# Feed-forward phase on VectorE: low-half split of the hidden tile made one slot later, layer-norm steps for the next group moved to earlier slots

A Trainium2 kernel in raw Bass, reviewed for correctness before it was run.

## The reference

~~~python
import numpy as np
import jax
import jax.numpy as jnp
def _softmax(x, axis=-1):
    return jax.nn.softmax(x, axis=axis)
def _gelu(x):
    return jax.nn.gelu(x, approximate=True)
def _silu(x):
    return jax.nn.silu(x)
def _sigmoid(x):
    return jax.nn.sigmoid(x)
def _layernorm(x, axis=-1, eps=1e-05):
    m = jnp.mean(x, axis=axis, keepdims=True)
    v = jnp.var(x, axis=axis, keepdims=True)
    return (x - m) / jnp.sqrt(v + eps)
def _scatter_add(tgt, idx, src, axis=0):
    return tgt.at[idx].add(src)
def _segment_sum(src, seg, n):
    return jax.ops.segment_sum(src, seg, n)
kernel_name = 'mk_decoder_preln_d1_seqx_r4_f8b758'
def setup_inputs(seed: int=0):
    np.random.seed(seed)
    _w = jnp.asarray
    def _rec_inputs():
        import jax
        import jax.numpy as jnp
        _rk = jax.random.key(seed)
        x = -0.0002928 + 1 * jax.random.normal(jax.random.fold_in(_rk, 1), (16, 128, 256), jnp.float32)
        _lenS = 128 - jax.random.randint(jax.random.fold_in(_rk, 7), (16,), 0, max(1, 128 // 4) + 1, jnp.int32)
        _lenS2 = 128 - jax.random.randint(jax.random.fold_in(_rk, 8), (16,), 0, max(1, 128 // 4) + 1, jnp.int32)
        _ctx_512P = jax.random.normal(jax.random.fold_in(_rk, 11), (16, 16, 128), jnp.float32)
        _ctx_512c = jax.random.dirichlet(jax.random.fold_in(_rk, 511), 0.3 * jnp.ones((16,), jnp.float32), (16, 128))
        _ctx_512t = jnp.einsum('bsk,bkd->bsd', _ctx_512c, _ctx_512P)
        _ctx_512t = _ctx_512t * jax.lax.rsqrt(jnp.mean(jnp.square(_ctx_512t)) + 1e-12) * 0.953939
        ctx_512 = -1.52775e-05 + 0.999936 * (_ctx_512t + 0.3 * jax.random.normal(jax.random.fold_in(_rk, 611), (16, 128, 128), jnp.float32))
        return (x, ctx_512)
    x, ctx_512 = _rec_inputs()
    def _L0_attn_setup():
        import jax, jax.numpy as jnp
        import numpy as np
        CLIP_VAL = 8
        FRACTION_BITS = 12
        SCALE = float(2 ** FRACTION_BITS)
        EPS = 1.0 / SCALE
        HEADS = 16
        DIM_HEAD = 64
        def make_fxp(x):
            c = CLIP_VAL - EPS
            x = jnp.clip(x, -c, c)
            return jnp.trunc(x * SCALE) / SCALE
        key = jax.random.key(seed)
        k1, k2, k3, k4 = jax.random.split(key, 4)
        B, N, D = (4, 512, 256)
        inner = HEADS * DIM_HEAD
        x = jax.random.normal(k1, (B, N, D), dtype=jnp.float32)
        w_qkv = jax.random.normal(k2, (3 * inner, D), dtype=jnp.float32) * D ** (-0.5)
        w_proj = jax.random.normal(k3, (D, inner), dtype=jnp.float32) * inner ** (-0.5)
        b_proj = jax.random.normal(k4, (D,), dtype=jnp.float32) * 0.01
        return {'x': x, 'w_qkv': w_qkv, 'w_proj': w_proj, 'b_proj': b_proj}
    _L0_attn_all = _L0_attn_setup()
    _L0_attn_in = {k: v for k, v in _L0_attn_all.items() if k in ('w_qkv', 'w_proj', 'b_proj')}
    del _L0_attn_all
    def _L0_xattn_setup():
        import jax, jax.numpy as jnp
        import numpy as np
        NUM_HEADS = 16
        HEAD_DIM = 64
        Q_DIM = 256
        KV_DIM = 128
        INNER = NUM_HEADS * HEAD_DIM
        key = jax.random.key(seed)
        ks = jax.random.split(key, 7)
        B, N, M = (32, 128, 512)
        q = jax.random.normal(ks[0], (B, N, Q_DIM), dtype=jnp.float32)
        kv = jax.random.normal(ks[1], (B, M, KV_DIM), dtype=jnp.float32)
        Wq = jax.random.normal(ks[2], (Q_DIM, INNER), dtype=jnp.float32) / np.sqrt(Q_DIM)
        Wk = jax.random.normal(ks[3], (KV_DIM, INNER), dtype=jnp.float32) / np.sqrt(KV_DIM)
        Wv = jax.random.normal(ks[4], (KV_DIM, INNER), dtype=jnp.float32) / np.sqrt(KV_DIM)
        Wo = jax.random.normal(ks[5], (INNER, Q_DIM), dtype=jnp.float32) / np.sqrt(INNER)
        bo = jax.random.normal(ks[6], (Q_DIM,), dtype=jnp.float32) * 0.01
        return {'q': q, 'kv': kv, 'Wq': Wq, 'Wk': Wk, 'Wv': Wv, 'Wo': Wo, 'bo': bo}
    _L0_xattn_all = _L0_xattn_setup()
    _L0_xattn_in = {k: v for k, v in _L0_xattn_all.items() if k in ('Wq', 'Wk', 'Wv', 'Wo', 'bo')}
    del _L0_xattn_all
    def _L0_ffn_setup():
        import jax, jax.numpy as jnp
        import numpy as np
        D_MODEL, D_FF, NUM_EXPERTS, RANK, TOP_K = (256, 1024, 8, 16, 2)
        B, S = (8, 512)
        def _expert_ffn(h, wi_w, wo_w, A, Bm):
            inter = jnp.einsum('bsd,fd->bsf', h, wi_w)
            lora = jnp.einsum('bsr,fr->bsf', jnp.einsum('bsd,rd->bsr', h, A), Bm)
            inter = jax.nn.relu(inter + lora)
            return jnp.einsum('bsf,df->bsd', inter, wo_w)
        key = jax.random.key(seed)
        ks = jax.random.split(key, 8)
        hidden_states = jax.random.normal(ks[0], (B, S, D_MODEL), dtype=jnp.float32)
        wi_w = jax.random.normal(ks[1], (D_FF, D_MODEL), dtype=jnp.float32) * (1.0 / np.sqrt(D_MODEL))
        wo_w = jax.random.normal(ks[2], (D_MODEL, D_FF), dtype=jnp.float32) * (1.0 / np.sqrt(D_FF))
        lora_As = jax.random.uniform(ks[3], (NUM_EXPERTS, RANK, D_MODEL), dtype=jnp.float32, minval=-1.0, maxval=1.0) / np.sqrt(D_MODEL)
        lora_Bs = jax.random.normal(ks[4], (NUM_EXPERTS, D_FF, RANK), dtype=jnp.float32) * 0.02
        top_k_indices = jnp.arange(TOP_K, dtype=jnp.int32)
        top_k_values = jax.random.uniform(ks[5], (TOP_K,), dtype=jnp.float32)
        return {'hidden_states': hidden_states, 'wi_w': wi_w, 'wo_w': wo_w, 'lora_As': lora_As, 'lora_Bs': lora_Bs, 'top_k_indices': top_k_indices, 'top_k_values': top_k_values}
    _L0_ffn_all = _L0_ffn_setup()
    _L0_ffn_in = {k: v for k, v in _L0_ffn_all.items() if k in ('wi_w', 'wo_w', 'lora_As', 'lora_Bs', 'top_k_indices', 'top_k_values')}
    del _L0_ffn_all
    return {'x': x, 'ctx_512': ctx_512, 'L0_attn_w_qkv': _L0_attn_in['w_qkv'], 'L0_attn_w_proj': _L0_attn_in['w_proj'], 'L0_attn_b_proj': _L0_attn_in['b_proj'], 'L0_xattn_Wq': _L0_xattn_in['Wq'], 'L0_xattn_Wk': _L0_xattn_in['Wk'], 'L0_xattn_Wv': _L0_xattn_in['Wv'], 'L0_xattn_Wo': _L0_xattn_in['Wo'], 'L0_xattn_bo': _L0_xattn_in['bo'], 'L0_ffn_wi_w': _L0_ffn_in['wi_w'], 'L0_ffn_wo_w': _L0_ffn_in['wo_w'], 'L0_ffn_lora_As': _L0_ffn_in['lora_As'], 'L0_ffn_lora_Bs': _L0_ffn_in['lora_Bs'], 'L0_ffn_top_k_indices': _L0_ffn_in['top_k_indices'], 'L0_ffn_top_k_values': _L0_ffn_in['top_k_values']}
def reference(x, ctx_512, L0_attn_w_qkv, L0_attn_w_proj, L0_attn_b_proj, L0_xattn_Wq, L0_xattn_Wk, L0_xattn_Wv, L0_xattn_Wo, L0_xattn_bo, L0_ffn_wi_w, L0_ffn_wo_w, L0_ffn_lora_As, L0_ffn_lora_Bs, L0_ffn_top_k_indices, L0_ffn_top_k_values):
    import jax
    import jax.numpy as jnp
    def _L0_attn_ref(x, w_qkv, w_proj, b_proj):
        import jax, jax.numpy as jnp
        import numpy as np
        CLIP_VAL = 8
        FRACTION_BITS = 12
        SCALE = float(2 ** FRACTION_BITS)
        EPS = 1.0 / SCALE
        HEADS = 16
        DIM_HEAD = 64
        def make_fxp(x):
            c = CLIP_VAL - EPS
            x = jnp.clip(x, -c, c)
            return jnp.trunc(x * SCALE) / SCALE
        B, N, D = x.shape
        h, d = (HEADS, DIM_HEAD)
        scale = d ** (-0.5)
        qkv = jnp.einsum('bnd,ed->bne', x, w_qkv)
        q, k, v = jnp.split(qkv, 3, axis=-1)
        tohd = lambda t: t.reshape(B, N, h, d).transpose(0, 2, 1, 3)
        q, k, v = (make_fxp(tohd(q)), make_fxp(tohd(k)), make_fxp(tohd(v)))
        dots = make_fxp(jnp.einsum('bhnd,bhmd->bhnm', q, k) * scale)
        attn = make_fxp(jax.nn.softmax(dots, axis=-1))
        attn = make_fxp(attn)
        out = make_fxp(jnp.einsum('bhnm,bhmd->bhnd', attn, v))
        out = out.transpose(0, 2, 1, 3).reshape(B, N, h * d)
        out = make_fxp(jnp.einsum('bne,de->bnd', out, w_proj) + b_proj)
        out = make_fxp(out)
        return out
    def _L0_xattn_ref(q, kv, Wq, Wk, Wv, Wo, bo):
        import jax, jax.numpy as jnp
        import numpy as np
        NUM_HEADS = 16
        HEAD_DIM = 64
        Q_DIM = 256
        KV_DIM = 128
        INNER = NUM_HEADS * HEAD_DIM
        B, N, _ = q.shape
        M = kv.shape[1]
        scale = HEAD_DIM ** (-0.5)
        qh = (q @ Wq).reshape(B, N, NUM_HEADS, HEAD_DIM).transpose(0, 2, 1, 3)
        kh = (kv @ Wk).reshape(B, M, NUM_HEADS, HEAD_DIM).transpose(0, 2, 1, 3)
        vh = (kv @ Wv).reshape(B, M, NUM_HEADS, HEAD_DIM).transpose(0, 2, 1, 3)
        scores = jnp.einsum('bhnd,bhmd->bhnm', qh, kh) * scale
        attn = jax.nn.softmax(scores, axis=-1)
        out = jnp.einsum('bhnm,bhmd->bhnd', attn, vh)
        out = out.transpose(0, 2, 1, 3).reshape(B, N, INNER)
        return out @ Wo + bo
    def _L0_ffn_ref(hidden_states, wi_w, wo_w, lora_As, lora_Bs, top_k_indices, top_k_values):
        import jax, jax.numpy as jnp
        import numpy as np
        D_MODEL, D_FF, NUM_EXPERTS, RANK, TOP_K = (256, 1024, 8, 16, 2)
        B, S = (8, 512)
        def _expert_ffn(h, wi_w, wo_w, A, Bm):
            inter = jnp.einsum('bsd,fd->bsf', h, wi_w)
            lora = jnp.einsum('bsr,fr->bsf', jnp.einsum('bsd,rd->bsr', h, A), Bm)
            inter = jax.nn.relu(inter + lora)
            return jnp.einsum('bsf,df->bsd', inter, wo_w)
        out = jnp.zeros_like(hidden_states)
        for k in range(top_k_values.shape[0]):
            A = jnp.take(lora_As, top_k_indices[k], axis=0)
            Bm = jnp.take(lora_Bs, top_k_indices[k], axis=0)
            out = out + top_k_values[k] * _expert_ffn(hidden_states, wi_w, wo_w, A, Bm)
        return out
    x = x + _L0_attn_ref(_layernorm(x, axis=-1), L0_attn_w_qkv, L0_attn_w_proj, L0_attn_b_proj)
    x = x + _L0_xattn_ref(_layernorm(x, axis=-1), ctx_512, L0_xattn_Wq, L0_xattn_Wk, L0_xattn_Wv, L0_xattn_Wo, L0_xattn_bo)
    x = x + _L0_ffn_ref(_layernorm(x, axis=-1), L0_ffn_wi_w, L0_ffn_wo_w, L0_ffn_lora_As, L0_ffn_lora_Bs, L0_ffn_top_k_indices, L0_ffn_top_k_values)
    return x
_drawn_inputs = setup_inputs
def setup_inputs(seed=0):
    import zlib
    import numpy as np
    out = dict(_drawn_inputs(seed))
    spreads = {}
    factors = {'L0_attn_b_proj': 7.223,
     'L0_xattn_bo': 6.913,
     'L0_ffn_lora_As': 2.825,
     'L0_ffn_lora_Bs': 2.81,
     'L0_ffn_top_k_values': 8.0}
    for name, (base, spread) in spreads.items():
        noise = np.random.default_rng([zlib.crc32(name.encode()), seed]).standard_normal(out[name].shape)
        drawn = base * np.exp(spread * noise) if base else spread * noise
        out[name] = jnp.asarray(drawn.astype(out[name].dtype))
    for name, factor in factors.items():
        out[name] = (out[name] * factor).astype(out[name].dtype)
    return out
~~~

## The kernel before

This version passed the check below.

Parts that the change does not touch are left out, as marked.

~~~python
import numpy as np
import concourse.bass as bass
from concourse import mybir
from concourse.alu_op_type import AluOpType as ALU
F32 = mybir.dt.float32
F32R = mybir.dt.float32r
BF16 = mybir.dt.bfloat16
I16 = mybir.dt.int16
I32 = mybir.dt.int32
ACT = mybir.ActivationFunctionType
AX = mybir.AxisListType.X
P = 128
B, NT, D = 16, 128, 256
H, DH = 16, 64
E = H * DH
F = 1024
CTX = 128
RANK = 16
GB = 4
G = B // GB
TOK = GB * NT
KD = D // P
NP = H // 2
NF = F // P
FIX = 4096.0
GROW = 1.0 + 2.0 ** -22
LOW = -(8.0 * FIX - 1.0)
EPS = 1e-5
# ... lines 29 to 40 left out
BLOCKS = block_index(8)
def build(nc, x, ctx, w_qkv, w_proj, b_proj, Wq, Wk, Wv, Wo, bo, wi_w, wo_w, lora_As, lora_Bs,
# ... lines 43 to 101 left out
    p_f, _, nxt = place("p_f", [P, 8, NT], F32, at=nxt)
    wi_raw, _, nxt = place("wi_raw", [P, NF, D], F32, at=nxt)
    wd_raw, _, nxt = place("wd_raw", [P, KD, F], F32, at=nxt)
    lb_raw, _, nxt = place("lb_raw", [P, NF, 2, RANK], F32, at=nxt)
    lb1, _, nxt = place("lb1", [P, NF, 3, 2, RANK], F32, at=nxt)
    lb2, _, nxt = place("lb2", [P, NF, 3, 2, RANK], F32, at=nxt)
    la_raw, _, nxt = place("la_raw", [2 * RANK, D], F32, at=nxt)
    idx_sb, _, nxt = place("idx_sb", [1, 2], I32, at=nxt)
    hid0, _, nxt = place("hid0", [P, 2, TOK], F32, at=nxt)
    relu1, _, nxt = place("relu1", [P, TOK], F32, at=nxt)
    hid, _, nxt = place("hid", [P, TOK], F32, at=nxt)
    lowT, _, nxt = place("lowT", [96, TOK], F32R, at=nxt)
    assert nxt <= region_a + 4 * KD * 3 * E * 2
# ... lines 115 to 120 left out
    assert nxt <= region_b
    tile_hi, tile_lo = (oT_hi, oT2_hi), (oT_lo, oT2_lo)
    wiT_hi, _, nxt = place("wiT_hi", [P, KD, F], F32R, at=region_b)
    wiT_lo, _, nxt = place("wiT_lo", [P, KD, F], F32R, at=nxt)
    wdT_hi, _, nxt = place("wdT_hi", [P, NF, D], F32R, at=nxt)
    wdT_lo, _, nxt = place("wdT_lo", [P, NF, D], F32R, at=nxt)
    assert nxt <= region_b + 4 * 8 * E
    assert mem["at"] <= nc.sbuf_usable_end, mem["at"] - nc.sbuf_usable_end
    banks = [nc.alloc_psum_tensor(f"bank{i}", [P, 512], F32) for i in range(8)]
# ... lines 130 to 139 left out
    def sem(name):
        names.append(name)
        return nc.alloc_semaphore(name)
# ... lines 143 to 154 left out
    c_t, c_thi, c_tlo, c_u, c_u2 = (sem(n) for n in ("c_t", "c_thi", "c_tlo", "c_u", "c_u2"))
    c_g0, c_r1, c_g, c_ghi, c_glo, c_dn, c_x = (sem(n) for n in ("c_g0", "c_r1", "c_g", "c_ghi", "c_glo", "c_dn", "c_x"))
    g_const, g_rstd = sem("g_const"), sem("g_rstd")
    w_T, w_hi, w_lo = sem("w_T"), sem("w_hi"), sem("w_lo")
    idb = sem("idb")
    ln_bn, ln_mv, ln_xn, ln_T, ln_hi, ln_lo = (sem(n) for n in ("ln_bn", "ln_mv", "ln_xn", "ln_T", "ln_hi", "ln_lo"))
    g_veps = sem("g_veps")
    a_blk, a_sgn, a_ri, a_fx = sem("a_blk"), sem("a_sgn"), sem("a_ri"), sem("a_fx")
# ... lines 163 to 170 left out
    PREP = []
# ... lines 172 to 177 left out
    B_CHUNKS = [(Wq.rearrange("(t p) e -> p t e", p=P)[:, i, :], wq_hi[:, i, :], wq_lo[:, i, :]) for i in range(KD)]
# ... lines 179 to 181 left out
    C_PREP = [("la", 0, None)] + [("up", t, kt) for t in (0, 4) for kt in range(KD)]
    C_PREP += [("lb1", t, None) for t in (0, 4)] + [("lb2", t, None) for t in (0, 4)]
    C_PREP += [("down", t, None) for t in range(0, NF, 2)]
    C_BANKS = [banks[(2, 4, 5)[n % 3] if n < 9 else (6, 7, 3, 6)[n - 9]] for n in range(len(C_PREP))]
    C_PARTS = [range(0, 6), range(6, 9), range(9, len(C_PREP))]
    with nc.Block() as block:
# ... lines 188 to 226 left out
        def _(pool):
# ... lines 228 to 258 left out
            for s in range(NP):
# ... lines 260 to 262 left out
                if 1 <= s < 1 + len(B_CHUNKS):
                    _, hi, lo = B_CHUNKS[s - 1]
                    raw = raw_b[:, :] if len(hi.shape) == 2 else raw_b[:, :].rearrange("p (a d) -> p a d", d=hi.shape[2])
                    pool.wait_ge(ld_raw, 16 * s)
                    nc.gpsimd.tensor_tensor(lo, raw, hi.bitcast(F32), ALU.subtract).then_inc(wb_lo, 1)
            with pool.Fori(1, G) as g:
                for s in range(NP):
# ... lines 270 to 300 left out
        def _(pe):
# ... lines 302 to 323 left out
            def normed_T(n, prev_reads):
                wait(pe, ln_xn, n + 1)
                prev_reads()
                for kt in range(KD):
                    for b in range(GB):
                        last = pe.transpose(proj_ps[kt][:, b * P:(b + 1) * P], xn[:, b, kt * P:(kt + 1) * P],
                                            ident[:, :])
                    last.then_inc(ln_T, 1)
            def a_block(g, m, w0, moving_tokens):
                if m < 2:
# ... lines 334 to 578 left out
            def c_slot(g, s, first=False, drain=False):
                n = NF * g + s
                def up():
                    wait(pe, c_r1, n - 3)
# ... lines 583 to 590 left out
                if not drain and s > 0:
                    up()
                if s == NF - 1:
                    normed_T(2 * G + g + 1, lambda: wait(pe, c_tlo, g + 1))
                if not (first and s < 1) and not (drain and s >= 1):
                    p = (s - 1) % NF
                    wait(pe, c_g0, n)
                    pe.matmul(up_ps[p % 4][:, :], lb2T[:, p * P:(p + 1) * P], lowT[:, :], start=False, stop=True,
                              skip_group_check=True).then_inc(c_u2, 1)
                if not (first and s < 3):
                    p = (s - 3) % NF
                    wait(pe, c_glo, n - 2)
                    if p == 0 and first:
                        wait(pe, b_z, 2 * G)
                    elif p == 0:
                        wait(pe, c_x, 2 * g)
                    for b in range(GB):
                        last = split3(y_ps[b // 2][:, (b % 2) * D:(b % 2 + 1) * D],
                                      [t[p % 2][:, b * P:(b + 1) * P] for t in (tile_hi, tile_lo)],
                                      [w[:, p, :] for w in (wdT_hi, wdT_lo)], p == 0 and b % 2 == 0, p == NF - 1,
                                      skip_group_check=True)
                    last.then_inc(c_dn, 1)
                if s == 0 and not drain:
# ... lines 614 to 623 left out
                    up()
            for s in range(NF):
                c_slot(0, s, first=True)
            with pe.Fori(1, G) as g:
                for s in range(NF):
                    c_slot(g, s)
            for s in range(3):
                c_slot(G, s, drain=True)
        @block.scalar
        def _(act):
# ... lines 634 to 638 left out
            def xnT_high(n):
                for kt in range(KD):
                    wait(act, ln_T, 2 * n + kt + 1)
                    nc.scalar.copy(xnT_hi[:, kt, :], proj_ps[kt][:, :]).then_inc(ln_hi, 1)
            def sign_of(g, m):
# ... lines 644 to 761 left out
            def c_slot(g, s, first=False, drain=False):
                n = NF * g + s
                if s == NF - 1:
                    xnT_high(2 * G + g + 1)
                if not (first and s < 1) and not (drain and s >= 1):
                    p = (s - 1) % NF
                    wait(act, c_u2, n)
                    wait(act, c_g, n - 1)
# ... lines 770 to 773 left out
                    wait(act, c_dn, n - 2)
                    nc.scalar.copy(tile_hi[p % 2][:, :], hid[:, :]).then_inc(c_ghi, 1)
                if s == 0 and not drain:
                    wait(act, c_t, g + 1)
                    nc.scalar.copy(lowT[:, :], low_ps[0:96, :]).then_inc(c_thi, 1)
                    if first:
                        c_weights(C_PARTS[2])
            for s in range(NF):
                c_slot(0, s, first=True)
            with act.Fori(1, G) as g:
                for s in range(NF):
                    c_slot(g, s)
            c_slot(G, 0, drain=True)
        @block.vector
        def _(dve):
            V = nc.vector
            def norm_stats(n, g, batches=range(GB)):
                for b in batches:
                    i = V.bn_stats(bn_st[:, b, :], x_sb[:, bass.ds(g * GB + b, 1), :].rearrange("p a d -> p (a d)"))
# ... lines 793 to 797 left out
            def norm_moments():
                for b in range(GB):
                    i = V.bn_aggr(mv[:, b, :], bn_st[:, b, :])
                i.then_inc(ln_mv, 1)
            def norm_apply(n, g, T_count, batches=range(GB)):
                wait(dve, T_count[0], T_count[1])
                wait(dve, g_rstd, n + 1)
                for b in batches:
                    i = V.tensor_scalar(xn[:, b, :], x_sb[:, bass.ds(g * GB + b, 1), :].rearrange("p a d -> p (a d)"),
                                        mv[:, b, 0:1], rstd[:, b:b + 1], ALU.subtract, ALU.mult)
                if GB - 1 in batches:
                    i.then_inc(ln_xn, 1)
            dve.wait_ge(ld_x0, 16)
            norm_stats(0, 0)
            dve.wait_ge(ln_bn, 1)
            norm_moments()
            norm_apply(0, 0, (ln_T, 0))
            dve.wait_ge(g_const, 4)
            V.tensor_copy(ident_b[:, :], ident[:, :]).then_inc(idb, 1)
            for n, (what, t, kt) in enumerate(PREP):
# ... lines 818 to 822 left out
                V.scalar_tensor_tensor(lo, banks[n % 8][:, :], FIX * GROW if what == "qkv" else 1.0,
                                       hi.bitcast(F32), ALU.mult, ALU.subtract).then_inc(w_lo, 1)
            dve.wait_ge(ld_b, 16)
            dve.wait_ge(ld_xr, 48)
            V.tensor_scalar(bias_a[:, :], bias_a[:, :], FIX, None, ALU.mult).then_inc(idb, 1)
            def xnT_low(n):
                for kt in range(KD):
                    wait(dve, ln_hi, 2 * n + kt + 1)
                    V.tensor_tensor(xnT_lo[:, kt, :], proj_ps[kt][:, :], xnT_hi[:, kt, :].bitcast(F32),
                                    ALU.subtract).then_inc(ln_lo, 1)
            def fix_blocks(g, m, dsts, scales):
                for i in range(2):
# ... lines 835 to 845 left out
            def a_out(n):
# ... lines 847 to 849 left out
                V.scalar_tensor_tensor(oi[:, :], o_ps[:, :], GROW, near0[:, 0, :], ALU.mult,
                                       ALU.subtract).then_inc(a_oi, 1)
            def a_recip(n):
                wait(dve, a_e, 2 * n + 2)
                wait(dve, a_p, n)
                V.reciprocal(rsum[:, :], sums[:, :]).then_inc(a_rs, 1)
            def a_low(n):
                wait(dve, a_ohi, n + 1)
                V.tensor_tensor(oT_lo[:, :], oi[:, :], oT_hi[:, :].bitcast(F32), ALU.subtract).then_inc(a_olo, 1)
            def y_out(g):
                wait(dve, a_pj, NP * g)
                dve.wait_ge(wb_lo, len(B_CHUNKS))
                bias = bias_a[:, :].rearrange("p (a d) -> p a d", a=1).broadcast_to([P, 2, D])
                for j in range(2):
                    V.tensor_tensor(raw_b[:, j * TOK:(j + 1) * TOK].rearrange("p (a d) -> p a d", a=2),
                                    y_ps[j][:, :].rearrange("p (a d) -> p a d", a=2), bias, ALU.add).then_inc(a_z, 1)
            def fix_y(g, j, part):
                z, near = raw_b[:, j * TOK:(j + 1) * TOK], near0[:, j, :]
                count = 2 * (g - 1) + j + 1
                if part == 0:
                    wait(dve, a_z, count)
                    V.tensor_scalar(near, z, 0.5, -0.5, ALU.min, ALU.max).then_inc(a_zn, 1)
                    wait(dve, a_zn, count)
                    wait(dve, a_zf, count - 1)
                    V.scalar_tensor_tensor(zi[:, :], z, GROW, near, ALU.mult, ALU.subtract).then_inc(a_zi, 1)
                else:
                    wait(dve, a_zi, count)
                    V.tensor_scalar(z, zi[:, :], LOW, 1.0 / FIX, ALU.max, ALU.mult).then_inc(a_zf, 1)
                    wait(dve, a_zf, count)
                    if j == 1:
                        wait(dve, a_x, 2 * g - 1)
                    add_rows(g - 1, j, z, a_x)
            def between_groups(g, s, first, drain):
                if s == 1 and not drain:
                    norm_stats(g + 1, (g + 1) % G)
                if s == 2 and not drain:
                    norm_moments()
                if not first:
                    for slot, j, part in ((3, 0, 0), (4, 0, 1), (6, 1, 0), (7, 1, 1)):
                        if s == slot or drain and s == 2:
                            fix_y(g, j, part)
                if s in (3, 5) and not drain:
                    norm_apply(g + 1, (g + 1) % G, (ln_T, 2 * g + 2), (0, 1) if s == 3 else (2, 3))
            def a_slot(g, s, first=False, drain=False):
                n = NP * g + s
                base = block_index(s)
                lag2 = not (first and s < 2) and not (drain and s >= 2)
                if not drain:
                    if s == 2:
                        wait(dve, ln_bn, g + 2)
                    qk(g, s, n)
                if lag2:
                    a_out(n - 2)
                if not (first and s == 0):
                    a_recip(n - 1)
                if not drain and s < 4:
                    if s == 0 and not first:
                        wait(dve, a_av, NP * g - 4)
                    if s == 2:
                        wait(dve, a_av, NP * g)
                    fix_blocks(g, base + 2, [v_sb[:, j % 4, 512 * (j // 4):512 * (j // 4) + 512]
                                             for j in (2 * s, 2 * s + 1)], (1.0, 1.0))
                if s == 2 and not first:
                    y_out(g)
                if lag2:
                    a_low(n - 2)
                if s == NP - 1:
                    xnT_low(g + 1)
                if not drain:
                    for i in range(2):
                        wait(dve, a_y, 2 * n + i + 1)
                        V.tensor_scalar(near0[:, i, :], y_sb[:, i, :], 0.5, -0.5, ALU.min, ALU.max).then_inc(a_near, 1)
                    for i in range(2):
                        wait(dve, a_near, 2 * n + i + 1)
                        V.scalar_tensor_tensor(si[:, i, :], y_sb[:, i, :], GROW, near0[:, i, :], ALU.mult,
                                               ALU.subtract).then_inc(a_si, 1)
                    for i in range(2):
                        wait(dve, a_si, 2 * n + i + 1)
                        V.tensor_scalar(si[:, i, :], si[:, i, :], LOW, None, ALU.max).then_inc(a_clip, 1)
                between_groups(g, s, first, drain)
            xnT_low(0)
            for s in range(NP):
                a_slot(0, s, first=True)
            with dve.Fori(1, G) as g:
                for s in range(NP):
                    a_slot(g, s)
            dve.wait_ge(ld_bb, 16)
            def b_v_rows(g, s, i):
                j = 2 * s + i
                wait(dve, b_blk, BLOCKS * g + block_index(s) + 2 + 2 * i)
                V.tensor_copy(v_sb[:, j % 4, 512 * (j // 4):512 * (j // 4) + 512], one_ps[:, :]).then_inc(b_v, 1)
            def b_k_rows(g, s):
                n = NP * g + s
                if isinstance(n, int) and n < 2:
                    wait(dve, a_S, 2 * (NP * G + s) - 2)
                wait(dve, b_S, 2 * n - 2)
                wait(dve, b_blk, BLOCKS * g + block_index(s) + (3 if s < 4 else 2))
                V.tensor_copy(k_sb[:, s % 2, :], one_ps[:, :]).then_inc(b_k, 1)
            def b_slot(g, s, first=False, drain=False):
                n = NP * g + s
                lag2 = not (first and s < 2) and not (drain and s >= 2)
                if not drain:
                    if s == 0:
                        wait(dve, b_chi, g + 1)
                        V.tensor_tensor(cT_lo[:, :], one_ps[:, :], cT_hi[:, :].bitcast(F32), ALU.subtract).then_inc(b_clo, 1)
                    if s == 4:
                        wait(dve, ln_bn, G + g + 2)
                if first:
                    for slot, j, part in ((3, 0, 0), (4, 0, 1), (5, 1, 0), (6, 1, 1)):
                        if s == slot:
                            fix_y(G, j, part)
                if (not (first and s == 0)) and not (drain and s >= 1):
                    for hh in range(2):
                        wait(dve, b_S, 2 * n - 1 + hh)
                        half = slice(GB * hh, GB * hh + GB)
                        V.reduce_max(mx[:, half], s_ps[hh][:, :].rearrange("p (a t) -> p a t", a=GB), AX).then_inc(b_mx, 1)
                    for hh in range(2):
                        half = slice(GB * hh, GB * hh + GB)
                        wait(dve, b_mx, 2 * n - 1 + hh)
                        V.tensor_scalar(neg_max[:, half], mx[:, half], -DH ** -0.5, None, ALU.mult).then_inc(b_nm, 1)
                if lag2:
                    wait(dve, b_T, n - 1)
                    if first and s == 2:
                        wait(dve, a_av, NP * G)
                    wait(dve, b_av, n - 2)
                    for hh in range(2):
                        i = V.tensor_copy(aT_sb[:, GB * hh:GB * hh + GB, :].rearrange("p a t -> p (a t)"),
                                          pT_ps[hh][:, :])
                    i.then_inc(b_pT, 1)
                if s == 4 and not drain:
                    norm_moments()
                if not drain:
                    av, count = (a_av, NP * G) if first else (b_av, NP * g)
                    if s == 0:
                        wait(dve, av, count - 4)
                    if s == 2:
                        wait(dve, av, count)
                    if s < 4:
                        b_v_rows(g, s, 0)
                    b_k_rows(g, s)
                if first and s < 2:
                    a_out(NP * G + s - 2)
                if first and s == 0:
                    a_recip(NP * G - 1)
                if first and s == 2:
                    y_out(G)
                if (not (first and s == 0)) and not (drain and s >= 1):
                    wait(dve, b_e, n)
                    if first and s == 1:
                        wait(dve, a_p, NP * G)
                    wait(dve, b_p, n - 1)
                    V.reciprocal(rsum[:, :], sums[:, :]).then_inc(b_rs, 1)
                if not drain and s < 4:
                    b_v_rows(g, s, 1)
                if first and s < 2:
                    a_low(NP * G + s - 2)
                if lag2:
                    wait(dve, b_ohi, n - 1)
                    V.tensor_tensor(oT_lo[:, :], o_ps[:, :], oT_hi[:, :].bitcast(F32), ALU.subtract).then_inc(b_olo, 1)
                if s == 2 and not first:
                    wait(dve, b_pj, NP * g)
                    bias = bias_b[:, :].rearrange("p (a d) -> p a d", a=1).broadcast_to([P, 2, D])
                    for j in range(2):
                        V.tensor_tensor(near0[:, j, :].rearrange("p (a d) -> p a d", a=2),
                                        y_ps[j][:, :].rearrange("p (a d) -> p a d", a=2), bias, ALU.add).then_inc(b_z, 1)
                if not first:
                    for j in range(2):
                        if s == 4 + j or drain and s == 2:
                            wait(dve, b_z, 2 * g)
                            if j == 1:
                                wait(dve, b_x, 2 * g - 1)
                            add_rows(g - 1, j, near0[:, j, :], b_x)
                if not drain and s in (1, 3):
                    norm_stats(G + g + 1, (g + 1) % G, (0, 1) if s == 1 else (2, 3))
                if not drain and s in (5, 6):
                    norm_apply(G + g + 1, (g + 1) % G, (ln_T, 2 * (G + g) + 2), (0, 1) if s == 5 else (2, 3))
                if first and s == 7:
                    wait(dve, a_x, 2 * G)
                if s == NP - 1:
                    xnT_low(G + g + 1)
            for s in range(NP):
                b_slot(0, s, first=True)
            with dve.Fori(1, G) as g:
                for s in range(NP):
                    b_slot(g, s)
            dve.wait_ge(ld_top, 16)
            def c_weights(part):
                for n in part:
                    what, t, kt = C_PREP[n]
                    dve.wait_ge(cw_hi, n + 1)
                    bank = C_BANKS[n]
                    if what == "up":
                        i = V.tensor_tensor(wiT_lo[:, kt, t * P:t * P + 512], bank[:, :],
                                            wiT_hi[:, kt, t * P:t * P + 512].bitcast(F32), ALU.subtract)
                    elif what == "down":
                        lo, hi = (w[:, t:t + 2, :].rearrange("p a d -> p (a d)") for w in (wdT_lo, wdT_hi))
                        i = V.tensor_tensor(lo, bank[:, :], hi.bitcast(F32), ALU.subtract)
                    elif what in ("lb1", "lb2"):
                        third = (lb1T if what == "lb1" else lb2T)[64:96, t * P:t * P + 512]
                        i = V.tensor_tensor(third, bank[64:96, :], third.bitcast(F32), ALU.subtract)
                    else:
                        for j in range(4):
                            i = V.tensor_tensor(laT_lo[:, :, 32 * j:32 * j + 32],
                                                bank[:, 0:64].rearrange("p (k r) -> p k r", k=KD),
                                                laT_hi[:, :, 32 * j:32 * j + 32].bitcast(F32), ALU.subtract)
                    i.then_inc(cw_lo, 1)
            for s in range(2):
                b_slot(G, s, drain=True)
                c_weights(C_PARTS[s])
            def c_slot(g, s, first=False, drain=False):
                n = NF * g + s
                if not drain:
                    if s == 4:
                        wait(dve, ln_bn, 2 * G + g + 2)
                    if s > 0:
                        c_expert0(g, s, n)
                    if s == 4:
                        norm_moments()
                if s == NF - 1:
                    xnT_low(2 * G + g + 1)
                if not (first and s < 1) and not (drain and s >= 1):
                    p = (s - 1) % NF
                    wait(dve, c_r1, n)
                    wait(dve, c_glo, n - 1)
                    V.scalar_tensor_tensor(hid[:, :], relu1[:, :], top_sb[:, 1:2], hid0[:, p % 2, :], ALU.mult,
                                           ALU.add).then_inc(c_g, 1)
                    wait(dve, c_ghi, n)
                    V.tensor_tensor(tile_lo[p % 2][:, :], hid[:, :], tile_hi[p % 2][:, :].bitcast(F32),
                                    ALU.subtract).then_inc(c_glo, 1)
                if not drain and s == 0:
                    wait(dve, c_thi, g + 1)
                    V.tensor_tensor(lowT[32:64, :], low_ps[32:64, :], lowT[32:64, :].bitcast(F32),
                                    ALU.subtract).then_inc(c_tlo, 1)
                    if first:
                        c_weights(C_PARTS[2])
                    c_expert0(g, s, n)
                    if first:
                        b_slot(G, 2, drain=True)
                if s == 2 and not first:
                    wait(dve, c_dn, NF * g)
                    for j in range(2):
                        add_rows(g - 1, j, y_ps[j][:, :], c_x)
                if not drain and s in (1, 3):
                    norm_stats(2 * G + g + 1, (g + 1) % G, (0, 1) if s == 1 else (2, 3))
                if not drain and s in (5, 6):
                    norm_apply(2 * G + g + 1, (g + 1) % G, (ln_T, 2 * (2 * G + g) + 2), (0, 1) if s == 5 else (2, 3))
                if first and s == NF - 1:
                    wait(dve, b_x, 2 * G)
            def c_expert0(g, s, n):
                wait(dve, c_u, n + 1)
                V.tensor_scalar(hid0[:, s % 2, :], up_ps[s % 4][:, :], 0.0, top_sb[:, 0:1], ALU.max,
                                ALU.mult).then_inc(c_g0, 1)
            for s in range(NF):
                c_slot(0, s, first=True)
            with dve.Fori(1, G) as g:
                for s in range(NF):
                    c_slot(g, s)
            for s in range(3):
                c_slot(G, s, drain=True)
INPUTS = ["x", "ctx_512", "L0_attn_w_qkv", "L0_attn_w_proj", "L0_attn_b_proj", "L0_xattn_Wq", "L0_xattn_Wk",
          "L0_xattn_Wv", "L0_xattn_Wo", "L0_xattn_bo", "L0_ffn_wi_w", "L0_ffn_wo_w", "L0_ffn_lora_As",
          "L0_ffn_lora_Bs", "L0_ffn_top_k_indices", "L0_ffn_top_k_values"]
def kernel(**inputs):
    import concourse.bacc as bacc
    from concourse.bass_utils import run_bass_kernel_spmd
    nc = bacc.Bacc("TRN2", target_bir_lowering=False, num_devices=1)
    arrays, args = {}, []
    for name in INPUTS:
        a = np.ascontiguousarray(inputs[name])
        arrays[f"in_{name}"] = a
        args.append(nc.dram_tensor(f"in_{name}", a.shape, mybir.dt.from_np(a.dtype), kind="ExternalInput").ap())
    out = nc.dram_tensor("out", (B, NT, D), F32, kind="ExternalOutput").ap()
    build(nc, *args, out)
    r = run_bass_kernel_spmd(nc, [arrays], core_ids=[0])
    return r.results[0]["out"]
~~~

## The change

In the feed-forward phase, VectorE used to write `hid`, wait for ScalarE's `tile_hi` copy of it and subtract at once, so it sat idle through a round trip to ScalarE in every slot. The change moves the `tile_lo` subtraction into the next slot, where `c_ghi` should already have arrived, and lengthens the tail by one slot to match. The next group's layer norm also starts earlier: statistics in slots 0 and 1, moments in slot 3 and application in slots 4 and 5. The normalized rows are then ready well before the transposes in slot 7.

~~~diff
--- before.py
+++ after.py
@@ -1058,25 +1058,27 @@
                 c_weights(C_PARTS[s])
             def c_slot(g, s, first=False, drain=False):
                 n = NF * g + s
                 if not drain:
-                    if s == 4:
+                    if s == 3:
                         wait(dve, ln_bn, 2 * G + g + 2)
                     if s > 0:
                         c_expert0(g, s, n)
-                    if s == 4:
+                    if s == 3:
                         norm_moments()
                 if s == NF - 1:
                     xnT_low(2 * G + g + 1)
+                if not (first and s < 2) and not (drain and s >= 2):
+                    p = (s - 2) % NF
+                    wait(dve, c_ghi, n - 1)
+                    V.tensor_tensor(tile_lo[p % 2][:, :], hid[:, :], tile_hi[p % 2][:, :].bitcast(F32),
+                                    ALU.subtract).then_inc(c_glo, 1)
                 if not (first and s < 1) and not (drain and s >= 1):
                     p = (s - 1) % NF
                     wait(dve, c_r1, n)
                     wait(dve, c_glo, n - 1)
                     V.scalar_tensor_tensor(hid[:, :], relu1[:, :], top_sb[:, 1:2], hid0[:, p % 2, :], ALU.mult,
                                            ALU.add).then_inc(c_g, 1)
-                    wait(dve, c_ghi, n)
-                    V.tensor_tensor(tile_lo[p % 2][:, :], hid[:, :], tile_hi[p % 2][:, :].bitcast(F32),
-                                    ALU.subtract).then_inc(c_glo, 1)
                 if not drain and s == 0:
                     wait(dve, c_thi, g + 1)
                     V.tensor_tensor(lowT[32:64, :], low_ps[32:64, :], lowT[32:64, :].bitcast(F32),
                                     ALU.subtract).then_inc(c_tlo, 1)
@@ -1088,12 +1090,12 @@
                 if s == 2 and not first:
                     wait(dve, c_dn, NF * g)
                     for j in range(2):
                         add_rows(g - 1, j, y_ps[j][:, :], c_x)
-                if not drain and s in (1, 3):
-                    norm_stats(2 * G + g + 1, (g + 1) % G, (0, 1) if s == 1 else (2, 3))
-                if not drain and s in (5, 6):
-                    norm_apply(2 * G + g + 1, (g + 1) % G, (ln_T, 2 * (2 * G + g) + 2), (0, 1) if s == 5 else (2, 3))
+                if not drain and s in (0, 1):
+                    norm_stats(2 * G + g + 1, (g + 1) % G, (0, 1) if s == 0 else (2, 3))
+                if not drain and s in (4, 5):
+                    norm_apply(2 * G + g + 1, (g + 1) % G, (ln_T, 2 * (2 * G + g) + 2), (0, 1) if s == 4 else (2, 3))
                 if first and s == NF - 1:
                     wait(dve, b_x, 2 * G)
             def c_expert0(g, s, n):
                 wait(dve, c_u, n + 1)
~~~

## The check

The check is the build for the chip, then a run in the instruction-level simulator with its race detector on. The run must end, and the outputs must be finite and agree with the reference within bounds. The ways it can end:

A. it passes
B. a data race: two accesses to the same memory (SBUF, PSUM or DRAM) that nothing orders, a PSUM bank conflict among them
C. a semaphore race: a wait that different increments can meet, or an increment or clear that is not ordered with a wait and can change what the wait sees
D. deadlock or hang: instructions wait on each other for ever, whether the build finds the cycle, the simulator stops, or the run times out
E. NaN or inf turns up in an output or on the way
F. wrong values: finite, but they differ from the reference by more than the check allows
G. a read of memory that was never written or still holds another tile's data, or an access out of bounds
H. the build refuses the kernel: no space, an operand or instruction that the hardware rules do not allow, or a check of the builder such as low-precision accumulation
I. the chip stops the program with an error

## The review, before the run

Notation: slot n = NF*g + s, NF = 8, G = 4, so 32 blocks run through the phase.

**Counts.** The new `tile_lo` part runs for n = 2..33: it is skipped at `first and s < 2` and runs in drain slots 0 and 1. That gives 32 increments of `c_glo`, for blocks 0..31. PE's last wait, drain slot 2, is `c_glo` >= 34-2 = 32, which is met. `c_g` still gets 32 increments (n = 1..32). The wait `c_ghi` >= n-1 reaches 32 at n = 33, and ScalarE's drain slot 0 supplies it. Safe.

**Deadlock.** VectorE slot n needs `c_ghi` n-1 from ScalarE slot n-1. That needs `c_g` n-1 from VectorE slot n-1 and `c_dn` n-3 from PE slot n-1. PE slot n-1 needs `c_glo` n-3 from VectorE slot n-2. Every edge points backwards. At s == 2, `wait(dve, c_dn, NF * g)` needs `c_glo` = NF*g, which is now made in slot 1, still earlier. At slot 7, PE's `normed_T` needs `ln_xn` from slot 5. No cycle.

**`hid`.** The `tile_lo` read is ordered after the write by `c_g`, then ScalarE, then `c_ghi` n-1. The next write follows `wait(dve, c_glo, n - 1)` and the same `c_ghi`. Safe.

**`tile_lo` and `tile_hi`.** Block b overwrites block b-2. ScalarE's copy of b waits `c_dn` >= b-1, and VectorE's subtraction waits for that copy. The `tile_hi` read of block b-2 ends before `c_g` of block b. The B-phase use of `oT_lo` is closed by the `b_pj` wait in `b_slot(G, 2, drain=True)`. Safe.

**Layer norm.**
- `bn_st` is rewritten in slot 0, after the previous moments were observed through `g_rstd`.
- `mv` is rewritten in slot 3. The previous apply was observed through `ln_xn`, `ln_T` and `ln_hi` in slot 7.
- `wait(dve, ln_bn, 2 * G + g + 2)` moved together with the moments.
- `xn` is still guarded by `ln_T`.
- For `x_sb`, group 1 is read at g = 0 after `b_x` >= 5 was seen, and group 2 at g = 1 after `b_x` >= 7. Group 3 is read at g = 2 after `b_x` >= 8. The wrapped read of group 0 at g = 3 follows `c_x` through PE and `c_dn`.

**`hid0`, the place that deserves the least trust.** It has two buffers. `c_expert0` in slot n writes `hid0[:, n % 2, :]`. The `hid` instruction in slot n-1 reads `hid0[:, (n-2) % 2, :]`, the same bytes.

In the old code `wait(dve, c_ghi, n)` stood right after the `hid` instruction. VectorE could not reach the next `c_expert0` until ScalarE had seen `c_g`, so the read was known to be complete. That wait has moved to the next slot, behind `c_expert0`.

Take n = 2 in the first group. Slot 1 reads `hid0[:, 0, :]` and raises `c_g` to 1. Slot 2 opens with `c_expert0`, which waits only `c_u` >= 3 and writes `hid0[:, 0, :]`.

The `c_u` path goes through PE's `up()`, which waits `c_r1` n-3. PE's earlier waits are `c_g0` 1 in slot 1 and, in later slots, `c_glo` n-3. None of the visible waits comes from the `hid` instruction of slot n-1 or anything after it.

Nor does another VectorE wait fill the gap. `ln_bn` at s == 3 covers only up to slot 1, and `g_rstd` only up to the moments of slot 3. Only s == 0 and s == 1 are covered, through `c_thi`.

What remains is program order on one engine. The VectorE page of the Trainium skill says the pipeline drain is no data-visibility fence, but measures that for read-after-write only. This is write-after-read, where in-order streaming should keep the values right.

The detector is the question. The kernel guards this same kind of hazard elsewhere: `wait(dve, c_glo, n - 1)` protects `hid` from VectorE's own earlier read and has no other purpose. `wait(dve, a_zf, count - 1)` does the same for `zi`. That suggests an engine's own unfinished read counts as unordered. A wait on `c_g` >= n-1 before `c_expert0` would close the gap.

**Others.** PSUM banks, shapes, dtypes and arithmetic are unchanged. No new tile is allocated.

Chances: A 0.41, B 0.51, C 0.02, D 0.03, E 0.005, F 0.015, G 0.005, H 0.004, I 0.001.

Forecast: B

## The result

The version failed with a data race.

~~~text
RaceCondition: Single-core race (core 0)
WRITE(hid0_110) without proper synchronization with prior op READ(hid0_110) which is DVE instruction #1058, but this WRITE is only synchronized with DVE instructions through #1053.
Prior Instruction I-6468 : DVE TensorScalarPtr wait:S[c_r1]>=1 out=[dt.float32@hid_112_set:[[512, 128], [1, 512]]] in=[dt.float32@relu1_111_set:[[512, 128], [1, 512]], dt.float32@top_sb_98_set+1:[[2, 128], [1, 1]], dt.float32@hid0_110_set:[[1024, 128], [1, 512]]] op0=AluOpType.mult reverse0=False op1=AluOpType.add reverse1=False apply_transpose=False is_tensor_scalar_addr=False is_scalar_tensor_tensor=True is_tensor_tensor_scan=False negate_second_output=False  update:S[c_g]++1
Current Instruction I-6472 : DVE TensorScalarPtr wait:S[c_u]>=3 out=[dt.float32@hid0_110_set:[[1024, 128], [1, 512]]] in=[dt.float32@bank6_set:[[512, 128], [1, 512]], 0, dt.float32@top_sb_98_set:[[2, 128], [1, 1]]] op0=AluOpType.max reverse0=False op1=AluOpType.mult reverse1=False apply_transpose=False is_tensor_scalar_addr=False is_scalar_tensor_tensor=False is_tensor_tensor_scan=False negate_second_output=False  update:S[c_g0]++1
~~~

## The repair

A later version passed the same check. Against the failing version:

~~~diff
--- before.py
+++ after.py
@@ -1093,18 +1093,19 @@
                         add_rows(g - 1, j, y_ps[j][:, :], c_x)
                 if not drain and s in (0, 1):
                     norm_stats(2 * G + g + 1, (g + 1) % G, (0, 1) if s == 0 else (2, 3))
                 if not drain and s in (4, 5):
                     norm_apply(2 * G + g + 1, (g + 1) % G, (ln_T, 2 * (2 * G + g) + 2), (0, 1) if s == 4 else (2, 3))
                 if first and s == NF - 1:
                     wait(dve, b_x, 2 * G)
             def c_expert0(g, s, n):
                 wait(dve, c_u, n + 1)
+                wait(dve, c_g, n - 1)
                 V.tensor_scalar(hid0[:, s % 2, :], up_ps[s % 4][:, :], 0.0, top_sb[:, 0:1], ALU.max,
                                 ALU.mult).then_inc(c_g0, 1)
             for s in range(NF):
                 c_slot(0, s, first=True)
             with dve.Fori(1, G) as g:
                 for s in range(NF):
                     c_slot(g, s)
             for s in range(3):
                 c_slot(G, s, drain=True)
~~~

## Why

**The two instructions.** The tool names a read and a write of `hid0`, both by VectorE.

- The read is the `scalar_tensor_tensor` that makes `hid`. It carries `wait:S[c_r1]>=1` and `update:S[c_g]++1`. The code writes `wait(dve, c_r1, n)`, so n = 1: first group, slot 1. There p = 0, so it reads `hid0[:, 0, :]`.
- The write is the `tensor_scalar` of `c_expert0`. It carries `wait:S[c_u]>=3`. The code writes `wait(dve, c_u, n + 1)`, so n = 2: first group, slot 2. It writes `hid0[:, s % 2, :]` with s = 2, the same half.

**Why they used to be ordered.** Before the change, `wait(dve, c_ghi, n)` stood directly after the `hid` instruction. ScalarE raises `c_ghi` by copying `hid`. Its wait for that `hid` is not among the printed lines, but the old version passed the race check, so the copy must have been ordered after the `hid` instruction. The count could therefore arrive only after the `hid` instruction had completed and its read of `hid0` had ended. VectorE passed this wait in slot 1 before it reached `c_expert0` in slot 2.

**What the change did.** The `tile_lo` part moved to the next slot with `wait(dve, c_ghi, n - 1)`. That covers the same `hid` instruction, but stands after `c_expert0` for every s > 0. In slot 2 the write therefore comes first, and the wait that would have covered the read comes second.

The only wait shown on the write is on `c_u`, which PE raises. The tool shows that this does not carry completion of the read. The read is DVE instruction #1058, and the write is "only synchronized with DVE instructions through #1053".

**Which slots.** By the lines printed, s = 2 to 7 of each group lose the ordering. At s = 0 the `c_ghi` wait precedes `c_expert0`. At s = 1 the `c_thi` wait of slot 0 lies between read and write, assuming ScalarE waits for `c_g` n among its left-out lines. The tool reported only the n = 2 case.

**The repair.** One line is added in `c_expert0`:

`wait(dve, c_g, n - 1)`

The `hid` instruction of slot n-1 raises `c_g` to n-1 when it completes, and it is the last reader of `hid0[:, n % 2, :]`. At n = 2 the wait is for 1, which is exactly the increment on the instruction named as the prior read. This is a real completion wait on the reader, so it orders the two accesses and does not merely silence the check.

It cannot hang. VectorE issues the `hid` instruction of slot n-1 earlier in its own program order, so the count always arrives. At n = 0 and n = 1 it asks for -1 and 0, which need no increment.

**What did not have to be undone.** The repair leaves the moved `tile_lo` subtraction, the longer tail and the new slots for `norm_stats`, `norm_moments` and `norm_apply` as they were, and that version passed.

**Not settled.** The evidence does not show which instruction is #1053, nor which wait brought VectorE's knowledge up to it. It also does not show the time the added wait costs.

## On a chip

No run on a chip is shown, so harm is not settled. The Trainium skill's VectorE page measures stale data for a same-engine read followed too closely after a write, and gives no measurement for a write by a later instruction after a read. With a strictly in-order VectorE queue and the reader issued first, wrong values look unlikely, but that is an inference.

## The review in hindsight

The review forecast the right letter and the exact pair: "Slot 1 reads `hid0[:, 0, :]` and raises `c_g` to 1. Slot 2 opens with `c_expert0`, which waits only `c_u` >= 3". The tool's `c_r1>=1` and `c_u>=3` confirm both slots.

The deciding step was to ask what the removed `wait(dve, c_ghi, n)` had protected besides its own subtraction, and then to see that its new place lies behind `c_expert0`. The question left open was whether the detector counts an engine's own unfinished read. The review leaned to yes, at 0.51 against 0.41, from the kernel's habits, `wait(dve, c_glo, n - 1)` for `hid` and `wait(dve, a_zf, count - 1)` for `zi`. The wait it proposed on `c_g` is the repair that passed.

One detail can be added to a sentence that holds: "Only s == 0 and s == 1 are covered, through `c_thi`." At s = 0 the moved `c_ghi` wait itself already precedes `c_expert0` and is enough. This does not affect the forecast.

## What to carry to other kernels

When a wait is moved later or into the next loop step, list every buffer whose last read it had proven finished, not only the operands of the instruction it moves with. Then find the first write of each such buffer after the old place and check that some wait still covers the read. Here the detector did not accept program order on VectorE as ordering for a write after a read, so for a double-buffered scratch tile that VectorE reads and rewrites, check that some wait or an explicit drain before the write proves the read complete, for example a wait on the reader's own semaphore or, as in the old code, on one that another engine raises only after it.
